# Retimed last-batch tail, spread-out loads of the routed pairs, and a new throttle on the slot scatters

A Trainium2 kernel in raw Bass, reviewed for correctness before it was run.

## The reference

~~~python
import numpy as np
import jax
import jax.numpy as jnp
def _softmax(x, axis=-1):
    return jax.nn.softmax(x, axis=axis)
def _gelu(x):
    return jax.nn.gelu(x, approximate=True)
def _silu(x):
    return jax.nn.silu(x)
def _sigmoid(x):
    return jax.nn.sigmoid(x)
def _layernorm(x, axis=-1, eps=1e-05):
    m = jnp.mean(x, axis=axis, keepdims=True)
    v = jnp.var(x, axis=axis, keepdims=True)
    return (x - m) / jnp.sqrt(v + eps)
def _scatter_add(tgt, idx, src, axis=0):
    return tgt.at[idx].add(src)
def _segment_sum(src, seg, n):
    return jax.ops.segment_sum(src, seg, n)
kernel_name = 'mk_sandwich_d1_jaxref_r8_afa092'
def setup_inputs(seed: int=0):
    np.random.seed(seed)
    _w = jnp.asarray
    def _L0_attn_setup():
        import jax, jax.numpy as jnp
        import numpy as np
        B, S, E, H = (4, 512, 128, 16)
        D = E // H
        def _phi(x):
            return jax.nn.elu(x) + 1.0
        key = jax.random.key(seed)
        k1, k2, k3 = jax.random.split(key, 3)
        x = jax.random.normal(k1, (B, S, E), dtype=jnp.float32)
        W_qkv = jax.random.normal(k2, (E, 3 * E), dtype=jnp.float32) * E ** (-0.5)
        b_qkv = jnp.zeros((3 * E,), dtype=jnp.float32)
        W_proj = jax.random.normal(k3, (E, E), dtype=jnp.float32) * E ** (-0.5)
        b_proj = jnp.zeros((E,), dtype=jnp.float32)
        return {'x': x, 'W_qkv': W_qkv, 'b_qkv': b_qkv, 'W_proj': W_proj, 'b_proj': b_proj}
    _L0_attn_in = _L0_attn_setup()
    def _L0_ffn_setup():
        import jax, jax.numpy as jnp
        import numpy as np
        EPS = 1e-05
        LN_EPS = 1e-05
        NUM_EXPERTS = 8
        TOP_K = 2
        HIDDEN = 128
        INTER = 256
        def _swiglu(x, wg, wu, wd):
            return jax.nn.silu(x @ wg) * (x @ wu) @ wd
        key = jax.random.key(seed)
        ks = jax.random.split(key, 10)
        B, S, H, I, E = (8, 512, HIDDEN, INTER, NUM_EXPERTS)
        std_h = 1.0 / np.sqrt(H)
        std_i = 1.0 / np.sqrt(I)
        return {'x': jax.random.normal(ks[0], (B, S, H), dtype=jnp.float32), 'ln_scale': jnp.ones((H,), dtype=jnp.float32), 'ln_bias': jnp.zeros((H,), dtype=jnp.float32), 'gate_w': jax.random.normal(ks[1], (E, H), dtype=jnp.float32) * 0.01, 'Wg': jax.random.normal(ks[2], (E, H, I), dtype=jnp.float32) * std_h, 'Wu': jax.random.normal(ks[3], (E, H, I), dtype=jnp.float32) * std_h, 'Wd': jax.random.normal(ks[4], (E, I, H), dtype=jnp.float32) * std_i, 'sWg': jax.random.normal(ks[5], (H, I), dtype=jnp.float32) * std_h, 'sWu': jax.random.normal(ks[6], (H, I), dtype=jnp.float32) * std_h, 'sWd': jax.random.normal(ks[7], (I, H), dtype=jnp.float32) * std_i}
    _L0_ffn_in = _L0_ffn_setup()
    _d = {'L0_attn_x': _L0_attn_in['x'], 'L0_attn_W_qkv': _L0_attn_in['W_qkv'], 'L0_attn_b_qkv': _L0_attn_in['b_qkv'], 'L0_attn_W_proj': _L0_attn_in['W_proj'], 'L0_attn_b_proj': _L0_attn_in['b_proj'], 'L0_ffn_ln_scale': _L0_ffn_in['ln_scale'], 'L0_ffn_ln_bias': _L0_ffn_in['ln_bias'], 'L0_ffn_gate_w': _L0_ffn_in['gate_w'], 'L0_ffn_Wg': _L0_ffn_in['Wg'], 'L0_ffn_Wu': _L0_ffn_in['Wu'], 'L0_ffn_Wd': _L0_ffn_in['Wd'], 'L0_ffn_sWg': _L0_ffn_in['sWg'], 'L0_ffn_sWu': _L0_ffn_in['sWu'], 'L0_ffn_sWd': _L0_ffn_in['sWd']}
    _x0 = _d['L0_attn_x']
    _d['L0_attn_x'] = jax.random.normal(jax.random.fold_in(jax.random.key(seed), 1), (8, 1024, 128), dtype=_x0.dtype)
    del _x0
    return _d
def reference(L0_attn_x, L0_attn_W_qkv, L0_attn_b_qkv, L0_attn_W_proj, L0_attn_b_proj, L0_ffn_ln_scale, L0_ffn_ln_bias, L0_ffn_gate_w, L0_ffn_Wg, L0_ffn_Wu, L0_ffn_Wd, L0_ffn_sWg, L0_ffn_sWu, L0_ffn_sWd):
    def _L0_attn_ref(x, W_qkv, b_qkv, W_proj, b_proj):
        import jax, jax.numpy as jnp
        import numpy as np
        B, S, E, H = (4, 512, 128, 16)
        D = E // H
        def _phi(x):
            return jax.nn.elu(x) + 1.0
        b, s, _ = x.shape
        qkv = (x @ W_qkv + b_qkv).reshape(b, s, 3, H, D)
        q, k, v = (qkv[:, :, 0], qkv[:, :, 1], qkv[:, :, 2])
        pq, pk = (_phi(q), _phi(k))
        kv = jnp.einsum('bshd,bshm->bhmd', pk, v)
        z = 1.0 / (jnp.einsum('bshd,bhd->bsh', pq, pk.sum(axis=1)) + 1e-06)
        attn = jnp.einsum('bshd,bhmd,bsh->bshm', pq, kv, z)
        attn = attn.reshape(b, s, H * D)
        _proj = attn @ W_proj + b_proj
        return attn
    def _L0_ffn_ref(x, ln_scale, ln_bias, gate_w, Wg, Wu, Wd, sWg, sWu, sWd):
        import jax, jax.numpy as jnp
        import numpy as np
        EPS = 1e-05
        LN_EPS = 1e-05
        NUM_EXPERTS = 8
        TOP_K = 2
        HIDDEN = 128
        INTER = 256
        def _swiglu(x, wg, wu, wd):
            return jax.nn.silu(x @ wg) * (x @ wu) @ wd
        B, S, H = x.shape
        xf = x.reshape(-1, H)
        mu = jnp.mean(xf, axis=-1, keepdims=True)
        var = jnp.var(xf, axis=-1, keepdims=True)
        xn = (xf - mu) * jax.lax.rsqrt(var + LN_EPS) * ln_scale + ln_bias
        logits = xn @ gate_w.T
        probs = jax.nn.softmax(logits, axis=-1)
        tk_probs, tk_idx = jax.lax.top_k(probs, TOP_K)
        tk_probs = tk_probs / (jnp.sum(tk_probs, axis=-1, keepdims=True) + EPS)
        onehot = tk_idx[..., None] == jnp.arange(NUM_EXPERTS)[None, None, :]
        w = jnp.sum(tk_probs[..., None] * onehot.astype(tk_probs.dtype), axis=1)
        out = _swiglu(xf, sWg, sWu, sWd)
        for e in range(NUM_EXPERTS):
            out = out + w[:, e:e + 1] * _swiglu(xf, Wg[e], Wu[e], Wd[e])
        return out.reshape(B, S, H)
    x = L0_attn_x
    x = x + _layernorm(_L0_attn_ref(_layernorm(x, axis=-1), L0_attn_W_qkv, L0_attn_b_qkv, L0_attn_W_proj, L0_attn_b_proj), axis=-1)
    x = x + _layernorm(_L0_ffn_ref(_layernorm(x, axis=-1), L0_ffn_ln_scale, L0_ffn_ln_bias, L0_ffn_gate_w, L0_ffn_Wg, L0_ffn_Wu, L0_ffn_Wd, L0_ffn_sWg, L0_ffn_sWu, L0_ffn_sWd), axis=-1)
    return x
_drawn_inputs = setup_inputs
def setup_inputs(seed=0):
    import zlib
    import numpy as np
    out = dict(_drawn_inputs(seed))
    spreads = {'L0_attn_b_qkv': (0.0, 0.1),
     'L0_attn_b_proj': (0.0, 0.1),
     'L0_ffn_ln_scale': (1.0, 0.2),
     'L0_ffn_ln_bias': (0.0, 0.1)}
    factors = {}
    for name, (base, spread) in spreads.items():
        noise = np.random.default_rng([zlib.crc32(name.encode()), seed]).standard_normal(out[name].shape)
        drawn = base * np.exp(spread * noise) if base else spread * noise
        out[name] = jnp.asarray(drawn.astype(out[name].dtype))
    for name, factor in factors.items():
        out[name] = (out[name] * factor).astype(out[name].dtype)
    return out
~~~

## The kernel before

This version passed the check below.

Parts that the change does not touch are left out, as marked.

~~~python
import concourse.bass as bass
from concourse import mybir
from contextlib import ExitStack
P = 128
E = 128
B, S = 8, 1024
NT = S // P
HEADS, D = 16, 8
INTER = 256
IC = INTER // P
NE = 8
TOK = B * S
W = 2 * P
CAP = TOK + W
ROW = E + 16
UNITS = 2 * TOK // W + NE
SLOTS = NE * CAP + NE * W
PADS = 2 * (NE * W + NE * W)
TILES = 2
WSLOTS = 4
XDEEP = 4
SLOTS_C = 4
LANES = 4
C_ADD_AT = (9, 14)
C_GROUPS = ((0, 1, 8), (1, 2, 8), (3, 2, 8), (5, 2, 6), (7, 1, 4))
C_HELD = 2
QU = 8
GROUPS = UNITS // QU
HALF = QU // 2
HALVES = UNITS // HALF
YB = 4
FIRST = 5
N1 = 32
N2 = UNITS - N1
J1 = N1 // QU
SEG = 2 * NE
FIRST_DONE = 48
LN_EPS = 1e-5
EPS = 1e-5
SHIFT = 17
X_STATS_AT = (16, 18, 19, 21, 22, 24, 25, 27)
PHI_AT = (15, 17, 20, 23, 26, 28, 31)
WEIGHTS_AT = (17, 19, 22, 23, 26, 27, 29)
ROUTER_AT = (50, 51, 52, 53, 54, 55, 56, 57, 58, 59, 60, 61, 62, 63, 64, 65, 66)
PRODUCTS_AT = (46, 53, 64, 72)
SLOTS_AT = (67, 68, 69, 70)
RANK_AT = 4
FIRST_XNORM = 4
STAGES = 7
LATE = 2
STRAND = 6
SPLIT_STEP = 47
SEVENTH = B - 2
RANKS_OF = {5: SEVENTH, 19: B - 1}
T_AT = (13, 14)
LOGITS_AT = 15
COUNT_AT = 21
X_AHEAD = 3
SLOTS7_FROM = 5
MAIN_FROM = 5
ROUTER_FROM = 15
WEIGHTS_FROM = 18
SLOTS_FROM = 19
TABLE_FROM = 21
U_AFTER = 12
UT_AFTER = (13, 14)
EXP_AFTER = {4: SEVENTH, 17: B - 1}
SCATTER_AFTER = (4, 16)
PADS_AFTER = 25
TABLE1_AT = tuple(range(1, 36, 2))
C_LOAD_AT = (55, 60)
C_FROM = 58
C_STRAND = 3
C_NORM_AFTER = (66, 67)
PACK_AT = 5
XNT_AT = 6
Q_AT = 6
XN_AT = 5
KEEP = 2 * NT * E + NT
def program(nc, x, w_qkv, b_qkv, w_proj, b_proj, ln_scale, ln_bias, gate_w, wg, wu, wd, swg, swu, swd, out):
    f32, f32r, bf16, i32 = mybir.dt.float32, mybir.dt.float32r, mybir.dt.bfloat16, mybir.dt.int32
    ALU, ACT, AX = mybir.AluOpType, mybir.ActivationFunctionType, mybir.AxisListType
    ds = bass.ds
    x_v = x.rearrange("b (p t) f -> b p (t f)", t=NT)
    out_v = out.rearrange("b (p t) f -> b p (t f)", t=NT)
    wgu_dram = nc.dram_tensor("wgu_dram", (NE, P, 2 * INTER), f32, kind="Internal").ap()
    slots_dram = nc.dram_tensor("slots_dram", (SLOTS, ROW), f32, kind="Internal").ap()
    routed_dram = nc.dram_tensor("routed_dram", (2 * TOK + PADS, E), f32, kind="Internal").ap()
    routed_v = routed_dram[0:2 * TOK, :].rearrange("(b p t) f -> b p (t f)", b=B, p=P)
    ctx = ExitStack()
    with ctx:
        def sb(name, shape, dt=f32):
            return ctx.enter_context(nc.sbuf_tensor(name, shape, dt))
        def pb(name):
            return ctx.enter_context(nc.psum_tensor(name, [P, 512], f32))
        def sem(name):
            return ctx.enter_context(nc.semaphore(name))
        wqkv = sb("wqkv", [P, 3 * E])
        wgu = [sb("wgu_slots", [P, NE, 2 * INTER]), sb("pair_rows", [P, NE, 2 * INTER])]
        wdn = sb("wdn", [P, NE, IC * E])
        swgu = sb("swgu", [P, 2 * INTER])
        swdn = sb("swdn", [P, IC * E])
        ident = sb("ident", [P, P])
        ones = sb("ones", [P, P])
        ones_bf = sb("ones_bf", [P, 512], bf16)
        tri = sb("tri", [P, P], bf16)
        head_mask = sb("head_mask", [P, HEADS])
        bias3 = sb("bias3", [P, 3 * E])
        bias_bf = sb("bias_bf", [P, 3 * E], bf16)
        bias_part = sb("bias_part", [P, 3 * E], bf16)
        bias_acc = sb("bias_acc", [P, 3 * E])
        gate_t = sb("gate_t", [P, NE])
        gate_s = sb("gate_s", [P, NE])
        gate_c = sb("gate_c", [P, NE])
        gate_b = sb("gate_b", [P, NE])
        ln_sc = sb("ln_sc", [P, 1])
        ln_bi = sb("ln_bi", [P, 1])
        ln_bi_w = sb("ln_bi_w", [P, P])
        minus1 = sb("minus1", [P, 1])
        warm = sb("warm", [P, 1])
        rank_of = sb("rank_of", [P, NE])
        region = sb("region", [P, NE])
        tok2 = sb("tok2", [P, B * NT])
        powers = sb("powers", [P, QU])
        lower8 = sb("lower8", [P, NE, NE])
        unit_no = sb("unit_no", [P, UNITS])
        pad_rows = sb("pad_rows", [P, TILES * NE, ROW])
        keep = sb("keep", [P, B, KEEP])
        gu_stage = keep[:, B - 2:B, 0:NE // 2 * 2 * INTER]
        u_rows_ = sb("u_rows", [P, 2, NT, ROW])
        u_row = [u_rows_[:, i, :, :] for i in range(2)]
        slot_i = [sb(f"slot_i{i}", [P, 2 * NT], i32) for i in range(2)]
        spare_rows = keep[:, 4:6, :].rearrange("p b n -> p (b n)")[:, 0:TILES * NE * ROW].rearrange("p (e n) -> p e n", n=ROW)
        xn = sb("xn", [P, NT, ROW])
        xnT = sb("xnT", [P, S])
        q_e = sb("q_e", [P, 2, 512])
        k_e = sb("k_e", [P, 2, 2, E])
        pqT = sb("pqT", [P, S])
        pk = sb("pk", [P, NT, E])
        v1 = sb("v1", [P, NT, ROW])
        kvm = sb("kvm", [P, E + HEADS])
        att = sb("att", [P, NT, E])
        zt = sb("zt", [P, 2, 2, HEADS])
        zr = sb("zr", [P, 2, 2, HEADS])
        nb_r = [sb(f"nb_r{i}", [P, 2 * NT]) for i in range(2)]
        uT = sb("uT", [P, S])
        st_a = sb("st_a", [P, NT, 6])
        st_r = [sb(f"st_r{i}", [P, 2 * NT, 6]) for i in range(2)]
        sum_a, gap_a, mean_a = (sb(f"{i}_a", [P, NT]) for i in ("sum", "gap", "mean"))
        sum_r, gap_r, mean_r, var_r = (sb(f"{i}_r", [P, 2 * NT]) for i in ("sum", "gap", "mean", "var"))
        ve_a, nt_a, r_a = (sb(f"{i}_a", [P, NT]) for i in ("ve", "nt", "r"))
        ve_r, nt_r = sb("ve_r", [P, 3 * NT]), sb("nt_r", [P, 3 * NT])
        r_r = [sb(f"r_r{i}", [P, 3 * NT]) for i in range(2)]
        r_4 = sb("r_4", [P, NT])
        ve = sb("ve", [P, 2 * NT])
        nt_ = sb("nt_", [P, 2 * NT])
        lg = sb("lg", [P, NT, NE])
        lg2 = sb("lg2", [P, NT, NE])
        cand = sb("cand", [P, NT, NE])
        oh1 = sb("oh1", [P, NT, NE])
        oh2 = sb("oh2", [P, NT, NE])
# ... lines 162 to 258 left out
        res_ready = sem("res_ready")
        lane_out = [sem("lane_out0"), sem("lane_out1"), sem("lane_out2"), sem("lane_out3")]
        pads_in = sem("pads_in")
        xb_in = [sem(f"xb_in{i}") for i in range(QU)]
        y_out = [[sem(f"y_out{i}_{t}") for t in range(TILES)] for i in range(YB)]
        stored = sem("stored")
        minus_set = sem("minus_set")
        pair_in = [sem(f"pair_in{i}") for i in range(SLOTS_C)]
        pair_sum, pair_read = sem("pair_sum"), sem("pair_read")
        count1 = sem("count1")
# ... lines 269 to 274 left out
        def pair(b):
            places = [wgu[1][:, i * NE // 2:(i + 1) * NE // 2, :].rearrange("p e n -> p (e n)") for i in range(2)]
            places += [pad_rows[:, :, :].rearrange("p e n -> p (e n)")[:, 0:2 * NT * E], u_rows_[:, :, :, :].rearrange("p a t n -> p (a t n)")[:, 0:2 * NT * E]]
            return places[b % SLOTS_C].rearrange("p (t c n) -> p t c n", c=2, n=E)
        def late(b):
            return is_int(b) and b >= B - LATE
# ... lines 281 to 297 left out
        def _(sp):
            def load_x(b):
                if b >= 2:
                    sp.wait_ge(x_loaded[b % 2], 16 * (b // 2))
                sp.dma_start(kept(b, 0, NT * E), x_v[b, :, :]).then_inc(x_loaded[b % 2], 16)
            load_x(0)
            sp.dma_start(wqkv[:, :], w_qkv).then_inc(w_loaded, 16)
            for i in range(3):
                sp.dma_start(bias3[i:i + 1, :], b_qkv.rearrange("(a n) -> a n", a=1)).then_inc(w_loaded, 16)
            sp.dma_start(gate_t[:, :], gate_w.rearrange("e f -> f e"), allow_slow_non_contiguous=True).then_inc(w_loaded, 16)
            sp.dma_start(ln_sc[:, :], ln_scale.rearrange("(f a) -> f a", a=1)).then_inc(w_loaded, 16)
            sp.dma_start(ln_bi[:, :], ln_bias.rearrange("(f a) -> f a", a=1)).then_inc(w_loaded, 16)
            load_x(1)
            sp.dma_start(swgu[:, 0:INTER], swg).then_inc(sw_loaded, 16)
            sp.dma_start(swgu[:, INTER:2 * INTER], swu).then_inc(sw_loaded, 16)
            sp.dma_start(swdn[:, :].rearrange("p (c n) -> p c n", c=IC), swd.rearrange("(c p) n -> p c n", p=P)).then_inc(sw_loaded, 16)
            for h in range(2):
                e = slice(h * NE // 2, (h + 1) * NE // 2)
                stage = gu_stage[:, h, :].rearrange("p (e n) -> p e n", e=NE // 2)
                sp.dma_start(stage[:, :, 0:INTER], wg[e, :, :].rearrange("e p n -> p e n")).then_inc(ew_loaded, 16)
                sp.dma_start(stage[:, :, INTER:2 * INTER], wu[e, :, :].rearrange("e p n -> p e n")).then_inc(ew_loaded, 16)
            for e in range(NE):
                sp.dma_start(wdn[:, e, :].rearrange("p (c n) -> p c n", c=IC), wd[e, :, :].rearrange("(c p) n -> p c n", p=P)).then_inc(ew_loaded, 16)
            sp.wait_ge(ew_loaded, 16 * (4 + NE))
            for h in range(2):
                e = slice(h * NE // 2, (h + 1) * NE // 2)
                sp.dma_start(wgu_dram[e, :, :].rearrange("e p n -> p e n"),
                             gu_stage[:, h, :].rearrange("p (e n) -> p e n", e=NE // 2)).then_inc(w_out, 16)
            sp.wait_ge(spares, 1)
            sp.dma_start(slots_dram[NE * CAP:SLOTS, :].rearrange("(p e) n -> p (e n)", p=P),
                         spare_rows.rearrange("p e n -> p (e n)")).then_inc(spare_in, 16)
            for b in range(2, B):
                if b == 4:
                    sp.wait_ge(spare_in, 16)
                if b == B - 2:
                    sp.wait_ge(w_out, 32)
                load_x(b)
            def load_weights(n):
                e = sp.value_load(unit_ei[0:1, n:n + 1], min_val=0, max_val=NE - 1)
                sp.dma_start(w_unit(n), wgu_dram[ds(e, 1), :, :].rearrange("e p n -> p (e n)")).then_inc(w_in[n % WSLOTS], 16)
            def load_unit(n):
                i = n % QU
                row = sp.value_load(unit_row[0:1, n:n + 1], min_val=0, max_val=SLOTS - W)
                sp.dma_start(xb[i // HALF][:, TILES * (i % HALF):TILES * (i % HALF) + TILES, :],
                             slots_dram[ds(row, W), :].rearrange("(p t) n -> p t n", t=TILES)).then_inc(xb_in[i], 16)
            def load_pads():
                sp.wait_ge(pads_ready, 1)
                for e in range(NE):
                    row = sp.value_load(pad_i[0:1, e:e + 1], min_val=0, max_val=NE * CAP - W)
                    sp.dma_start(slots_dram[ds(row, W), :].rearrange("(p t) n -> p (t n)", t=TILES),
                                 pad_rows[:, TILES * e:TILES * e + TILES, :].rearrange("p t n -> p (t n)")).then_inc(pads_in, 16)
            def load_pair(b):
                if b >= SLOTS_C:
                    sp.wait_ge(pair_read, b - SLOTS_C + 1)
                sp.dma_start(pair(b).rearrange("p t c n -> p (t c n)"), routed_v[b, :, :]).then_inc(pair_in[b % SLOTS_C], 16)
            def store(b):
                sp.wait_ge(res_ready, b + 1)
                sp.dma_start(out_v[b, :, :], kept(b, 0, NT * E)).then_inc(stored, 16)
            sp.wait_ge(table_ready, 1)
            sp.wait_ge(w_out, 32)
            for n in range(WSLOTS):
                load_weights(n)
            for lane in lane_out:
                sp.wait_ge(lane, 16 * (2 * NT // LANES) * FIRST)
            sp.wait_ge(xnT_ps, 2 * B)
            for n in range(HALF):
                load_unit(n)
            sp.wait_ge(sum_ps, B)
            for n in range(HALF, QU):
                load_unit(n)
            for n in range(UNITS - WSLOTS):
                sp.wait_ge(up_ps, n + 1)
                if n + WSLOTS == N1:
                    sp.wait_ge(table_ready, 2)
                load_weights(n + WSLOTS)
                if n == PADS_AFTER:
                    load_pads()
                if n % HALF == 0:
                    sp.wait_ge(yi_sb, n // HALF + 1)
                if n + QU < N1 or N1 <= n < UNITS - QU:
                    load_unit(n + QU)
                if n == N1 - 1:
                    sp.wait_ge(pads_in, 16 * NE)
                    for lane in lane_out:
                        sp.wait_ge(lane, 16 * (2 * NT // LANES) * B)
                    for i in range(QU):
                        load_unit(N1 + i)
                if n == C_LOAD_AT[0]:
                    for place in y_out:
                        for done in place:
                            sp.wait_ge(done, 16 * HALF * (FIRST_DONE // HALF // YB))
                    for b in range(SLOTS_C):
                        load_pair(b)
                if n == C_LOAD_AT[1]:
                    load_pair(SLOTS_C)
            for place in range(YB):
                for done in y_out[place]:
                    sp.wait_ge(done, 16 * HALF * len(range(place, HALVES, YB)))
            for b in range(FIRST, B):
                load_pair(b)
            for b in range(B):
                store(b)
            sp.wait_ge(stored, 16 * B)
        @block.gpsimd
        def _(pool):
            g = nc.gpsimd
            n = [0]
            def link(ins):
                n[0] += 1
                ins.then_inc(setup, 1)
            link(g.memset(ident[:, :], 0.0))
            link(g.memset(ones[:, :], 1.0))
            link(g.memset(ones_bf[:, :], 1.0))
            link(g.memset(tri[:, :], 1.0))
            link(g.memset(head_mask[:, :], 1.0))
            link(g.memset(lower8[:, :, :], 1.0))
            link(g.memset(lower16[:, :, :], 1.0))
            link(g.memset(through[:, 0:1], 0.0))
            link(g.memset(cum17[:, 0:1], 0.0))
            link(g.memset(base17[:, SEG:SEG + 1], float(NE * ((1 << SHIFT) + CAP))))
            for i in range(2):
                link(g.memset(u_row[i][:, :, E + 4:ROW], 0.0))
            link(g.memset(v1[:, :, E:E + 1], 1.0))
            link(g.memset(total[:, :], 0.0))
            link(g.memset(total_bf[:, :], 0.0))
            link(g.iota(rank_of[:, :], [[-1, NE]], base=NE, channel_multiplier=0, allow_small_or_imprecise_dtypes=True))
            for e in range(NE):
                link(g.memset(region[:, e:e + 1], float(e * CAP)))
            for e in range(NE):
                link(g.memset(expert_key[:, e:e + 1], float(e * ((1 << SHIFT) + CAP))))
            link(g.iota(first_row[:, :], [[W, N2]], base=0, channel_multiplier=0, allow_small_or_imprecise_dtypes=True))
            for i in range(QU):
                link(g.memset(powers[:, i:i + 1], float(NE ** i)))
            link(g.memset(unit_e[:, 0:2], 0.0))
            link(g.iota(tok2[:, :].rearrange("p (b t) -> p b t", b=B), [[2 * S, B], [2, NT]], base=0, channel_multiplier=2 * NT, allow_small_or_imprecise_dtypes=True))
            link(g.iota(unit_no[:, :], [[1, UNITS]], base=0, channel_multiplier=0, allow_small_or_imprecise_dtypes=True))
            pool.wait_ge(setup, n[0])
            link(g.affine_select(out=ident[:, :], in_=ident[:, :], compare_op=ALU.not_equal, fill=1.0, base=0, pattern=[[-1, P]], channel_multiplier=1))
            link(g.affine_select(out=tri[:, :], in_=tri[:, :], compare_op=ALU.is_gt, fill=0.0, base=0, pattern=[[1, P]], channel_multiplier=-1))
            link(g.affine_select(out=lower8[:, :, :], in_=lower8[:, :, :], compare_op=ALU.is_ge, fill=0.0, base=0, pattern=[[1, NE], [-1, NE]], channel_multiplier=0))
            link(g.affine_select(out=lower16[:, :, :], in_=lower16[:, :, :], compare_op=ALU.is_ge, fill=0.0, base=0, pattern=[[1, SEG], [-1, SEG]], channel_multiplier=0))
            link(g.affine_select(out=head_mask[:, :], in_=head_mask[:, :], compare_op=ALU.is_ge, fill=0.0, base=0, pattern=[[-D, HEADS]], channel_multiplier=1))
            pool.wait_ge(setup, n[0])
            g.affine_select(out=head_mask[:, :], in_=head_mask[:, :], compare_op=ALU.is_ge, fill=0.0, base=D - 1, pattern=[[D, HEADS]], channel_multiplier=-1).then_inc(consts, 1)
            link(g.memset(spare_rows, 0.0))
            link(g.memset(pad_rows[:, :, :], 0.0))
            pool.wait_ge(setup, n[0])
            link(g.iota(spare_rows[:, :, E:E + 1], [[2, TILES * NE], [0, 1]], base=2 * TOK + 2 * NE * W, channel_multiplier=2 * TILES * NE, allow_small_or_imprecise_dtypes=True))
            link(g.iota(pad_rows[:, :, E:E + 1], [[2 * P, TILES * NE], [0, 1]], base=2 * TOK, channel_multiplier=2, allow_small_or_imprecise_dtypes=True))
            pool.wait_ge(setup, n[0])
            pool.sem_inc(spares, 1)
            pool.wait_ge(ew_loaded, 16 * (4 + NE))
            def scatter(k, par):
                pool.wait_ge(slots_ready, k + 1)
                for i in range(2 * NT):
                    t, c = divmod(i, 2)
                    at = k * 2 * NT + i
                    if k < SEVENTH and i % LANES == 0 and at:
                        for lane in lane_out:
                            pool.wait_ge(lane, 16 * (at // LANES))
                    if k == SEVENTH and i == 0:
                        for lane in lane_out:
                            pool.wait_ge(lane, 16 * (at // LANES))
                    elif k >= SEVENTH and i % 2 == 0:
                        for one in (at - 3, at - 2):
                            pool.wait_ge(lane_out[one % LANES], 16 * (one // LANES + 1))
                    g.indirect_dma_start(slots_dram, bass.IndirectOffsetOnAxis(ap=slot_i[par][:, c * NT + t:c * NT + t + 1], axis=0),
                                         u_row[par][:, t, :], None).then_inc(lane_out[i % LANES], 16)
            def scatter_y(n):
                h, k = n // HALF, n % HALF
                if k == 0:
                    pool.wait_ge(yi_sb, h + 1)
                for t in range(TILES):
                    pool.wait_ge(y_sb, TILES * n + t + 1)
                    at = TILES * k + t
                    g.indirect_dma_start(routed_dram, bass.IndirectOffsetOnAxis(ap=yi[:, h % (2 * YB), at:at + 1], axis=0), yb[h % YB][:, at, :], None).then_inc(y_out[h % YB][t], 16)
            for k in range(SEVENTH):
                scatter(k, k % 2)
            for n in range(SCATTER_AFTER[0]):
                scatter_y(n)
            scatter(SEVENTH, SEVENTH % 2)
            for n in range(*SCATTER_AFTER):
                scatter_y(n)
            scatter(B - 1, (B - 1) % 2)
            for n in range(SCATTER_AFTER[1], UNITS):
                scatter_y(n)
        @block.tensor
        def _(pe):
            mm = nc.tensor.matmul
            pe.wait_ge(consts, 1)
            def gate_sums():
                pe.wait_ge(setup_ps, 1)
                mm(bank_h[0][:, 0:NE], ones[:, :], gate_s[:, :], start=True, stop=True)
                mm(bank_h[0][:, NE:2 * NE], ln_bi_w[:, :], gate_t[:, :], start=True, stop=True).then_inc(setup_ps, 1)
            def attn(k, uses):
                pe.wait_ge(kvm_sb, of(k, 1, 1))
                pe.wait_ge(pq_sb, of(k, 2, 2))
                for i in uses:
                    if i < 2:
                        pe.wait_ge(pk_sb, of(k, 4, 4))
                    else:
                        pe.wait_ge(att_sb, of(k, 4, i - 1))
                    for h in range(2):
                        t = 2 * i + h
                        last = mm(bank_p[i % 2][:, 256 * h:256 * h + E + HEADS], pqT[:, t * P:(t + 1) * P], kvm[:, :], start=True, stop=True)
                    last.then_inc(attn_ps, 1)
            def transpose_xn(f):
                pe.wait_ge(xn_act, of(f, 1, 1))
                for i in range(2):
                    if has(f - 2):
                        if i == 0:
                            pe.wait_ge(uT_sb, of(f, 2, -2))
                        else:
                            pe.wait_ge(rank_read, f - 1)
                    elif has(f - 1):
                        if i == 0:
                            pe.wait_ge(kvm_sb, f)
                        else:
                            pe.wait_ge(xnT_sb, 2 * f)
                    for t in range(4 * i, 4 * i + 4):
                        last = nc.tensor.transpose(bank_t[i][:, (t % 4) * P:(t % 4 + 1) * P], xn[:, t, 0:E], ident[:, :])
                    last.then_inc(xnT_ps, 1)
            def queries(f):
                for i in range(2):
                    pe.wait_ge(xnT_sb, of(f, 2, i + 1))
                    if not is_int(f) or f > 0:
                        pe.wait_ge(att_sb, of(f, 4, i - 1))
                    mm(bank_p[i][:, :], bias_bf[:, 0:E], ones_bf[:, :], start=True, stop=False)
                    mm(bank_p[i][:, :], wqkv[:, 0:E], xnT[:, i * 512:(i + 1) * 512], start=False, stop=True).then_inc(q_ps, 1)
            def keys_values(f):
                for i in range(4):
                    if i < 2:
                        pe.wait_ge(pq_sb, of(f, 2, i + 1))
                    else:
                        pe.wait_ge(pk_sb, of(f, 4, i - 1))
                    for h in range(2):
                        t = 2 * i + h
                        o = bank_p[i % 2][:, 256 * h:256 * h + 256]
                        mm(o, ones_bf[:, 0:P], bias_bf[:, E:3 * E], start=True, stop=False)
                        last = mm(o, xnT[:, t * P:(t + 1) * P], wqkv[:, E:3 * E], start=False, stop=True)
                    last.then_inc(kv_ps, 1)
                for t in range(NT):
                    if t % 2 == 0:
                        pe.wait_ge(pk_sb, of(f, 4, t // 2 + 1))
                    last = mm(bank_t[0][:, 0:E + 1], pk[:, t, :], v1[:, t, 0:E + 1], start=t == 0, stop=t == NT - 1)
                last.then_inc(sum_ps, 1)
            def shared(m, par, stage):
                half = 1 if stage in (3, 5, 6) else 0
                H = m * 2 + half
                k = par * 2 + half
                first = is_int(m) and m == 0 and half == 0
                def gate_up(c, which):
                    bank = ring[(k + 2 * c + which) % 4]
                    last = mm(bank[:, :], swgu[:, which * INTER + c * P:which * INTER + (c + 1) * P], uT_at(m)[:, half * 512:(half + 1) * 512], start=True, stop=True)
                    last.then_inc(sup_ps if which else sgate_ps, 1)
                if stage in (0, 3):
# ... lines 554 to 588 left out
            def ranks(m):
                pe.wait_ge(oh_ready, of(m, 1, 1))
                o = bank_t[1]
                if m == FIRST:
                    mm(o[:, 128:128 + NE], ones_bf[:, 0:P], total_bf[:, :], start=True, stop=True)
                oh = oh_bf[:, :, :].rearrange("p t e -> p (t e)")
# ... lines 595 to 598 left out
            def step(s, par):
# ... lines 600 to 607 left out
                for stage in range(STAGES):
# ... lines 609 to 612 left out
                    if stage == 1 and has(m):
                        transpose_u(m, 1 - par, range(1, 2))
                        logits(m)
                    if has(m) and stage == RANK_AT and m < SEVENTH:
                        ranks(m)
                    if has(s + 1) and stage == XNT_AT:
# ... lines 619 to 624 left out
            def last_batch(n):
                m = B - 1
                if n in T_AT:
                    transpose_u(m, m % 2, [T_AT.index(n)])
                if n == LOGITS_AT:
                    pe.wait_ge(uT_sb, 2 * B)
                    logits(m)
                if n in RANKS_OF:
                    ranks(RANKS_OF[n])
                if n == COUNT_AT:
                    pe.wait_ge(oh_ready, B + 1)
                    mm(bank_t[1][:, 128:128 + NE], ones_bf[:, 0:P], total_bf[:, :], start=True, stop=True).then_inc(cnt_ps, 1)
# ... lines 637 to 647 left out
            def group_experts():
                at = {i: 3 * (i if i >= 0 else QU + 2 + i) for i in range(-2, QU)}
                number = pe.snap(pack_reg, min_val=0, max_val=(1 << 3 * (QU + 2)) - 1)
                return {i: ((number >> at[i]) & (NE - 1)).with_bounds(min_val=0, max_val=NE - 1) for i in at}
            def transpose_x(x_bank_, i, j):
                k = i % QU
# ... lines 654 to 665 left out
            def down(n_, i, e, first):
# ... lines 667 to 673 left out
                last.then_inc(y_ps, 1)
            def group(j, one, first, final):
                e = group_experts()
                for i in range(QU):
                    n_ = j * QU + i
                    if one:
                        last_batch(n_)
                    if not (final and i >= QU - X_AHEAD):
                        pe.wait_ge(xbT_sb, n_ + 3 if one else n_ + 2)
                        transpose_x(bank_t[0 if one else (i + X_AHEAD) % 2], i + X_AHEAD, j)
                    pe.wait_ge(xbT_sb, n_ + 1)
                    gate_up(j, n_, i, first)
                    if i == PACK_AT and not final:
                        load_pack(j + 1)
                    if not first or i >= 2:
                        down(n_ - 2, (i - 2) % QU, e[i - 2], first and one and i < 4)
                return e
            def drain(j, e):
# ... lines 692 to 722 left out
        def _(act):
            A = nc.scalar.activation
# ... lines 725 to 790 left out
            def last_batch(n):
                m = B - 1
                if n == U_AFTER:
                    u_of(m, m % 2)
                if n in UT_AFTER:
                    uT_of(m, UT_AFTER.index(n))
                if n in EXP_AFTER:
                    router_exp(EXP_AFTER[n])
            act.wait_ge(minus_set, 1)
            A(warm[:, :], minus1[:, 0:1], ACT.Exp)
# ... lines 801 to 807 left out
            def y_of(n):
# ... lines 809 to 816 left out
                for t in range(TILES):
                    at = TILES * k + t
                    A(yb[h % YB][:, at, :], y_bank(n)[:, t * E:(t + 1) * E], ACT.Copy, scale=yw[:, h % (2 * YB), at:at + 1]).then_inc(y_sb, 1)
            def c_norm(g):
                first, batches, act_tiles = C_GROUPS[g]
                act.wait_ge(rc_ready, g + 1)
                for h in range(batches):
                    for t in range(act_tiles):
                        y = kept(first + h, (NT + t) * E, (NT + t + 1) * E)
                        at = slice(h * NT + t, h * NT + t + 1)
                        ins = A(y, y, ACT.Identity, bias=shift[:, g % 2, at], scale=r_c[:, g % 2, at])
                        if t == act_tiles - 1:
                            ins.then_inc(y_normed, 1)
# ... lines 830 to 857 left out
        def _(dv):
# ... lines 859 to 992 left out
            def norms(k, g, par):
# ... lines 994 to 999 left out
                wait(c)
                at = slice(a if k is not None else NT + a, NT + z)
                yield from rsqrt(r_r[par][:, at], ve_r[:, at], nt_r[:, at])
                if is_int(k) and k == 1:
                    dv.wait_ge(spare_in, 16)
                    dv.wait_ge(w_out, 32)
                if k is not None and (not is_int(k) or k >= 2):
                    for lane in lane_out:
                        dv.wait_ge(lane, 16 * (2 * NT // LANES) * (k - 1))
                    dv.sem_inc(dve_passed, 1)
                v.scalar_tensor_tensor(out=nb_r[par][:, a:z], in0=mean_r[:, a:z], scalar=-0.5, in1=r_r[par][:, NT + a:NT + z], op0=ALU.mult, op1=ALU.mult).then_inc(norm_done, 1)
# ... lines 1011 to 1103 left out
            def slots(m, par):
                dv.wait_ge(rank_ps, of(m, 1, 1))
                wait(total_at[0])
                if m == FIRST:
                    v.tensor_copy(cnt[:, :], bank_t[1][:, 128:128 + NE]).then_inc(count1, 1)
                v.tensor_tensor(pos[:, :, :], bank_t[1][:, 64:128].rearrange("p (t e) -> p t e", e=NE), per_e(region[:, :]), ALU.add).then_inc(rank_read, 1)
# ... lines 1110 to 1138 left out
            def numbers(a, z):
                groups, at = slice(a // QU, z // QU), slice(a, z)
                u = slice(2 + a, 2 + z)
                inc(v.tensor_scalar(unit_row[:, at], pk_i[:, at], (1 << SHIFT) - 1, None, ALU.bitwise_and))
                c = inc(v.tensor_scalar(unit_w[:, at], pk_i[:, at], SHIFT, None, ALU.arith_shift_right))
                yield
                wait(c)
                inc(v.tensor_copy(unit_ef[:, at], unit_w[:, at]))
                inc(v.tensor_scalar(unit_ei[:, at], unit_w[:, at], float(NE - 1), None, ALU.min))
                c = inc(v.tensor_scalar(unit_e[:, u], unit_w[:, at], float(NE - 1), None, ALU.min))
                yield
                wait(c)
# ... lines 1151 to 1154 left out
                inc(v.tensor_reduce(own_f[:, groups], own_terms[:, groups, :], AX.X, ALU.add))
                before = unit_e[:, at].rearrange("p (g u) -> p g u", u=QU)
                c = inc(v.scalar_tensor_tensor(out=before_i[:, groups], in0=before[:, :, 1], scalar=float(NE), in1=before[:, :, 0], op0=ALU.mult, op1=ALU.add))
                yield
# ... lines 1159 to 1264 left out
            def step(s, par):
                side = [(phi(s) if has(s) else nothing(), PHI_AT),
                        (x_first(1, 1) if is_int(s) and s == 0 else x_stats(s + 2, par) if has(s + 2) else nothing(), X_STATS_AT),
                        (weights(s - 2, par) if has(s - 2) and not late(s - 2) else nothing(), WEIGHTS_AT),
                        (router(s - 1, 1 - par) if has(s - 1) else nothing(), ROUTER_AT),
                        (slots(s - 1, 1 - par) if has(s - 1) and s <= SEVENTH else nothing(), SLOTS_AT),
                        (products(s - 1, 1 - par) if has(s - 1) and not late(s - 1) else nothing(), PRODUCTS_AT),
                        (table1() if s == FIRST + 2 else nothing(), TABLE1_AT)]
                if is_int(s) and s == 0:
                    for _ in side[0][0]:
                        for _ in range(FIRST_XNORM):
                            next(side[1][0], None)
                for i, _ in enumerate(main(s, par)):
                    for strand, at in side:
                        if i in at:
                            next(strand, None)
                    yield i
                assert s <= SEVENTH or not any(next(strand, None) for strand, _ in side)
                for strand, _ in side:
                    for _ in strand:
# ... lines 1285 to 1321 left out
            def c_sums(g):
                first, batches, _ = C_GROUPS[g]
                for b in range(first, first + batches):
                    dv.wait_ge(pair_in[b % SLOTS_C], 16 * (b // SLOTS_C + 1))
                    v.tensor_tensor(pair(b)[:, :, 0, :], pair(b)[:, :, 0, :], pair(b)[:, :, 1, :], ALU.add).then_inc(pair_sum, 1)
                    yield
# ... lines 1328 to 1350 left out
            def c_norm(g):
                first, batches, act_tiles = C_GROUPS[g]
                dv.wait_ge(rc_ready, g + 1)
                for h in range(batches):
                    for t in range(act_tiles, NT):
                        y = kept(first + h, (NT + t) * E, (NT + t + 1) * E)
                        at = slice(h * NT + t, h * NT + t + 1)
                        inc(v.tensor_scalar(y, y, r_c[:, g % 2, at], shift[:, g % 2, at], ALU.mult, ALU.add))
            def c_add(g, k):
                first, batches, _ = C_GROUPS[g]
# ... lines 1361 to 1404 left out
            tail = weights(m, m % 2)
            pieces = [(0, seventh, min(RANKS_OF)), (SLOTS7_FROM, second_last(SEVENTH), T_AT[0]), (MAIN_FROM, main(B, B % 2), T_AT[0]),
                      (ROUTER_FROM, router(m, m % 2), max(RANKS_OF)), (WEIGHTS_FROM, some(tail, 5), N1),
                      (SLOTS_FROM, closing(m, tail), COUNT_AT), (TABLE_FROM, table2(), PADS_AFTER)]
            dv.wait_ge(sy_ps, 2 * (B - LATE))
            for n_ in range(N1):
# ... lines 1411 to 1432 left out
_INS = ['L0_attn_x', 'L0_attn_W_qkv', 'L0_attn_b_qkv', 'L0_attn_W_proj', 'L0_attn_b_proj', 'L0_ffn_ln_scale',
        'L0_ffn_ln_bias', 'L0_ffn_gate_w', 'L0_ffn_Wg', 'L0_ffn_Wu', 'L0_ffn_Wd', 'L0_ffn_sWg', 'L0_ffn_sWu', 'L0_ffn_sWd']
def kernel(**inputs):
# ... lines 1436 to 1441 left out
    for name in _INS:
        a = _np.ascontiguousarray(inputs[name])
        arrays[f"in_{name}"] = a
        args.append(nc.dram_tensor(f"in_{name}", a.shape, _mybir.dt.from_np(a.dtype), kind="ExternalInput").ap())
    args.append(nc.dram_tensor("out_dram", (B, S, E), _mybir.dt.float32, kind="ExternalOutput").ap())
# ... lines 1447 to 1450 left out
~~~

## The change

The change moves the last batch's transposes, logits, ranks, count and second table a few units later, so that PE, ACT and DVE do not stall on each other while expert units run. The routed pair loads are issued one at a time, every second unit, instead of four in a burst. The Pool queue stops waiting on its own slot scatters from batch 5 on, so later scatters go out back to back and the per-unit output scatters are not held up behind them.

~~~diff
--- before.py
+++ after.py
@@ -50,26 +50,26 @@
 LATE = 2
 STRAND = 6
 SPLIT_STEP = 47
 SEVENTH = B - 2
-RANKS_OF = {5: SEVENTH, 19: B - 1}
-T_AT = (13, 14)
-LOGITS_AT = 15
-COUNT_AT = 21
+RANKS_OF = {5: SEVENTH, 21: B - 1}
+T_AT = (14, 16)
+LOGITS_AT = 18
+COUNT_AT = 24
 X_AHEAD = 3
 SLOTS7_FROM = 5
 MAIN_FROM = 5
-ROUTER_FROM = 15
-WEIGHTS_FROM = 18
-SLOTS_FROM = 19
-TABLE_FROM = 21
+ROUTER_FROM = 18
+WEIGHTS_FROM = 21
+SLOTS_FROM = 22
+TABLE_FROM = 24
 U_AFTER = 12
-UT_AFTER = (13, 14)
-EXP_AFTER = {4: SEVENTH, 17: B - 1}
+UT_AFTER = (14, 16)
+EXP_AFTER = {4: SEVENTH, 20: B - 1}
 SCATTER_AFTER = (4, 16)
-PADS_AFTER = 25
+PADS_AFTER = 27
 TABLE1_AT = tuple(range(1, 36, 2))
-C_LOAD_AT = (55, 60)
+C_LOAD_AT = (55, 57, 59, 61, 63)
 C_FROM = 58
 C_STRAND = 3
 C_NORM_AFTER = (66, 67)
 PACK_AT = 5
@@ -385,12 +385,10 @@
                 if n == C_LOAD_AT[0]:
                     for place in y_out:
                         for done in place:
                             sp.wait_ge(done, 16 * HALF * (FIRST_DONE // HALF // YB))
-                    for b in range(SLOTS_C):
-                        load_pair(b)
-                if n == C_LOAD_AT[1]:
-                    load_pair(SLOTS_C)
+                if n in C_LOAD_AT:
+                    load_pair(C_LOAD_AT.index(n))
             for place in range(YB):
                 for done in y_out[place]:
                     sp.wait_ge(done, 16 * HALF * len(range(place, HALVES, YB)))
             for b in range(FIRST, B):
@@ -451,17 +449,11 @@
                 pool.wait_ge(slots_ready, k + 1)
                 for i in range(2 * NT):
                     t, c = divmod(i, 2)
                     at = k * 2 * NT + i
-                    if k < SEVENTH and i % LANES == 0 and at:
+                    if k < FIRST and i % LANES == 0 and at:
                         for lane in lane_out:
                             pool.wait_ge(lane, 16 * (at // LANES))
-                    if k == SEVENTH and i == 0:
-                        for lane in lane_out:
-                            pool.wait_ge(lane, 16 * (at // LANES))
-                    elif k >= SEVENTH and i % 2 == 0:
-                        for one in (at - 3, at - 2):
-                            pool.wait_ge(lane_out[one % LANES], 16 * (one // LANES + 1))
                     g.indirect_dma_start(slots_dram, bass.IndirectOffsetOnAxis(ap=slot_i[par][:, c * NT + t:c * NT + t + 1], axis=0),
                                          u_row[par][:, t, :], None).then_inc(lane_out[i % LANES], 16)
             def scatter_y(n):
                 h, k = n // HALF, n % HALF
~~~

## The check

The check is the build for the chip, then a run in the instruction-level simulator with its race detector on. The run must end, and the outputs must be finite and agree with the reference within bounds. The ways it can end:

A. it passes
B. a data race: two accesses to the same memory (SBUF, PSUM or DRAM) that nothing orders, a PSUM bank conflict among them
C. a semaphore race: a wait that different increments can meet, or an increment or clear that is not ordered with a wait and can change what the wait sees
D. deadlock or hang: instructions wait on each other for ever, whether the build finds the cycle, the simulator stops, or the run times out
E. NaN or inf turns up in an output or on the way
F. wrong values: finite, but they differ from the reference by more than the check allows
G. a read of memory that was never written or still holds another tile's data, or an access out of bounds
H. the build refuses the kernel: no space, an operand or instruction that the hardware rules do not allow, or a check of the builder such as low-precision accumulation
I. the chip stops the program with an error

## The review, before the run

**Scatter lanes (highest risk).** Each batch issues 16 indirect DMAs, four on each `lane_out` semaphore, and each adds 16. A lane therefore stands at 64 times the number of finished batches. The intermediate waits are these:
- DVE `norms(k)` waits `16 * (2 * NT // LANES) * (k - 1)`, which is 320 for k=6 and 384 for k=7.
- SP waits `16 * (2 * NT // LANES) * FIRST`, which is 320.
- SP waits 512 at `n == N1 - 1`.

Before the change, Pool waited for all lanes at 320 before DMA 80, the first of batch 5, and at 384 before DMA 96. Each lane had at most one DMA in flight, so 320 could only mean that batches 0 to 4 had landed.

Now the condition is `k < FIRST and i % LANES == 0 and at`. The last Pool wait is at `at` = 76, for 304. DMAs 76–79 go out after it, then batch 5's DMAs 80–95 follow with no lane wait. Lane 0 can hold 76, 80, 84, 88 and 92 together, so a wait for 320 can be met by 80 while 76 is still open.

The only other gate is `pool.wait_ge(slots_ready, k + 1)`. `slots(5)` runs in DVE step 6. `main(B, ...)` exists to finish batch 7, so step s appears to run `norms(s - 1)`. Before `slots(5)`, DVE has then observed only 256, meaning batches 0–3. The 320 wait for `norms(6)` comes a step later, with batch 5 already released. SP's 320 wait follows `table_ready`, and `table1` runs in step 7, so it meets the same overlap.

Pool program order does not help. The Trainium skill's DMA page says two DMAs on one queue are not ordered in completion, and that two in flight on one semaphore can satisfy a wait early. The rest of the file respects this. `load_x` waits on its own `x_loaded` before reusing it although each batch has its own `kept` region.

What hangs on the wait is real. `norms(6)` frees `u_row[0]`, which 76–79 still read, and SP's wait admits reads of `slots_dram` rows that 76–79 write. In simulated time batch 4 probably lands long before batch 5 starts, so values would be right. An ordering check would still object.

The 384 wait of `norms(7)` is also doubtful. It is clean only if it precedes the release of batch 6 in DVE order, and `SLOTS7_FROM` and `MAIN_FROM` are both 5. The 512 wait needs every increment and is clean.

**`y_out`.** It has several DMAs per semaphore, but the visible waits sit at group totals: 192 is 12 DMAs, units 0–47. The reuse of `yb` should order later groups behind that. It is unchanged.

**Pair loads.** The loop runs n = 0..67, so 55, 57, 59, 61 and 63 are all reached, and `C_LOAD_AT.index(n)` gives b = 0..4. The `y_out` wait at 55 still precedes every one. `load_pair(FIRST..)` continues at 5. Places 0–3 are overwritten no earlier than before. `load_pair(4)` waits `pair_read` 1, now later than before. DVE starts its sums at unit 58. It would hang only if it wanted pair 2 before PE reached unit 59, pair 3 before unit 61, or pair 4 before unit 63. `C_NORM_AFTER = (66, 67)` suggests it does not.

**Pads and second table.** `load_pads` moves to n=27, after `load_weights(31)`. SP stops for `table_ready` 2 at n=28. PE holds weights through unit 31, and units through 31 are loaded by n=23. `table2` is due by 27, so the margin remains.

**Tail order.** Logits at 18, exp after 20, ranks at 21, count at 24 and table from 24 keep the dependency order. `U_AFTER` stays 12 while `main(B)` may now run to 14. That could stall ACT against DVE if the strand ended late, which is a smaller hang risk.

**Numerics, shapes, allocation.** No arithmetic, tile or dtype changes.

The least trusted place is the first DMA of `scatter(5)`, against the waits for 320.

Chances: A 25%, B 7%, C 58%, D 7%, E 0.5%, F 1%, G 1%, H 0.5%, I 0%.

Forecast: C

## The result

The version failed with a semaphore race.

~~~text
SemaphoreRace: DVE (I-9226) waits for semaphore $167 lane_out0 >= 320, which can be met by Pool (I-2695) (incremented it to 272), Pool (I-2711) (incremented it to 288), Pool (I-2727) (incremented it to 304), Pool (I-2743) (incremented it to 320) and also by Pool (I-2695) (incremented it to 272), Pool (I-2711) (incremented it to 288), Pool (I-2727) (incremented it to 304), Pool (I-2768) (incremented it to 352): on hardware the wait may pass after either.
~~~

## The repair

A later version passed the same check. Against the failing version:

~~~diff
--- before.py
+++ after.py
@@ -444,19 +444,19 @@
             link(g.iota(pad_rows[:, :, E:E + 1], [[2 * P, TILES * NE], [0, 1]], base=2 * TOK, channel_multiplier=2, allow_small_or_imprecise_dtypes=True))
             pool.wait_ge(setup, n[0])
             pool.sem_inc(spares, 1)
             pool.wait_ge(ew_loaded, 16 * (4 + NE))
             def scatter(k, par):
                 pool.wait_ge(slots_ready, k + 1)
                 for i in range(2 * NT):
                     t, c = divmod(i, 2)
                     at = k * 2 * NT + i
-                    if k < FIRST and i % LANES == 0 and at:
+                    if i % (LANES if k < FIRST else 2 * NT) == 0 and at:
                         for lane in lane_out:
                             pool.wait_ge(lane, 16 * (at // LANES))
                     g.indirect_dma_start(slots_dram, bass.IndirectOffsetOnAxis(ap=slot_i[par][:, c * NT + t:c * NT + t + 1], axis=0),
                                          u_row[par][:, t, :], None).then_inc(lane_out[i % LANES], 16)
             def scatter_y(n):
                 h, k = n // HALF, n % HALF
                 if k == 0:
                     pool.wait_ge(yi_sb, h + 1)
                 for t in range(TILES):
~~~

## Why

**The fault.** `scatter(k, par)` on Pool issues 16 indirect DMAs per batch. Each ends in `.then_inc(lane_out[i % LANES], 16)`, so each lane gets four increments of 16 per batch. On lane 0 the DMA numbered `at` is the (at/4 + 1)-th. DMA 64 raises it to 272, 68 to 288, 72 to 304, 76 to 320, 80 to 336 and 84 to 352.

The change narrowed the Pool wait to `if k < FIRST and i % LANES == 0 and at:` and dropped the branches for `k == SEVENTH` and `k >= SEVENTH`. The last Pool wait on the lanes is then at `at` = 76, for `16 * (at // LANES)` = 304. DMA 76 goes out after it. Batch 5 starts at DMA 80 behind `pool.wait_ge(slots_ready, k + 1)` alone, which does not wait for DMAs 76–79.

In `norms`, DVE waits `16 * (2 * NT // LANES) * (k - 1)`. With 2 * NT // LANES = 4, that is 320 for k = 6, and it is meant to say that batches 0–4 have landed. Batches 0–3 give 256, so four more increments meet the wait.

The intended four are those of DMAs 64, 68, 72 and 76. The message's second set keeps 272, 288 and 304 and replaces the increment to 320 by the one to 352, which by the count is DMA 84. Batch 5 can supply it while DMA 76 is open. The numbers in the message are the order seen in the run, where 320 came before 352. The complaint is that nothing enforces that order.

By the same count SP's wait for `16 * (2 * NT // LANES) * FIRST`, also 320, looks open in the same way, though the line that raises `table_ready` ahead of it is left out. The tool reported only the DVE wait.

**The repair.** The condition becomes `i % (LANES if k < FIRST else 2 * NT) == 0 and at`. For batches 0–4 nothing changes. For batches 5, 6 and 7 it holds once, at `i` = 0, and Pool waits on every lane for 320, 384 and 448. DMA 80 can therefore not be issued until DMAs 76–79 have landed, so at 320 only batches 0–4 can have contributed.

The same argument covers the 384 that `norms` takes for k = 7. SP's 512 needs every increment. Inside batches 5–7 a lane may still hold four DMAs in flight, but no wait shown asks for a value inside those batches.

This is a cure. It adds the missing order between the DMAs and does not merely quiet the checker. It also keeps part of the change's aim, with one throttle per late batch instead of several.

**Not involved.** The failing and passing versions differ in that one condition. The retimed `T_AT`, `LOGITS_AT`, `COUNT_AT`, `RANKS_OF`, `UT_AFTER`, `EXP_AFTER` and the `*_FROM` values, `PADS_AFTER`, and the spread `C_LOAD_AT` loads all stay in the version that passed.

**Not settled.** The message names one race, and whether the 384 wait would also have been reported is not shown. The call that places `norms(6)`, and the line that increments `slots_ready`, are among the lines left out. The tie of I-9226 to `norms` rests on its being the only DVE wait shown that gives 320.

## On a chip

It could do harm: the skill's DMA page says that two DMAs in flight on one semaphore can let a wait pass before the earlier one has fully landed, and reports stale data from this on trn2. Here DVE's wait could pass while DMA 76 still reads `u_row[0]`, and SP's wait could pass before its row is in `slots_dram`, giving wrong rows. How often the timing would allow it on a chip is not shown.

## The review in hindsight

The forecast was right. The step that decided it was to find the last Pool wait (304, at `at` = 76) and then list what could be in flight on one lane: "Lane 0 can hold 76, 80, 84, 88 and 92 together, so a wait for 320 can be met by 80 while 76 is still open." The tool printed another member of that list, the increment to 352, which is DMA 84. The mechanism is the same.

It also asked what else could order batch 5 behind batch 4. It took `slots_ready` as closed after placing `slots(5)` ahead of the 320 wait, and refused Pool program order with the skill's rule on completion order. It expected the values to be right in simulated time, and so chose the semaphore race over wrong values.

The smaller hang risk it kept open, `U_AFTER` at 12 against `main(B)` running to 14, did not come about: the repaired version keeps those numbers and passes. No real flaw shows in the step that decided it.

## What to carry to other kernels

Before removing a wait that looks like a mere throttle on a producer's own DMAs, list every consumer that waits for an intermediate value of the same semaphore. Such a value means "the first n have landed" only if no later increment can be issued before those n are in. In the repair, the one wait on every lane before each late batch restored that condition at the values the consumers count to, and the check passed. DMAs on one queue are not ordered in completion, so program order on the issuing engine does not replace that wait.
